# A change to a kernel

A Trainium2 kernel in raw Bass for eight cores. Each change is traced through the code before it is run; then its result is given, and at the end why.

## The inputs

From the reference program:

~~~python
kernel_name = 'mk_macaron_d2_jaxref_r4_f19e78'
~~~

The reference program's inputs, by name, type and shape, before any split over the cores:

~~~text
L0_attn_x: float32 [2, 2048, 256]
L0_attn_q_w: float32 [256, 256]
L0_attn_k_w: float32 [256, 256]
L0_attn_v_w: float32 [256, 256]
L0_attn_Wq: float32 [16, 16, 16]
L0_attn_Wk: float32 [16, 16, 16]
L0_attn_g_w: float32 [256, 256]
L0_attn_g_b: float32 [256]
L0_attn_base_decay_logits: float32 [16, 16]
L0_attn_out_w: float32 [256, 256]
L0_attn_out_b: float32 [256]
L0_attn_ln_g: float32 [256]
L0_attn_ln_b: float32 [256]
L0_ffn_Win: float32 [256, 64]
L0_ffn_bin_: float32 [64]
L0_ffn_W1: float32 [64, 16]
L0_ffn_b1: float32 [64, 16]
L0_ffn_W2: float32 [64, 16]
L0_ffn_b2: float32 [64]
L0_ffn_Wout: float32 [64, 256]
L0_ffn_bout: float32 [256]
L1_attn_Wq: float32 [256, 256]
L1_attn_Wk: float32 [256, 256]
L1_attn_Wv: float32 [256, 256]
L1_attn_Wo: float32 [256, 256]
L1_attn_bo: float32 [256]
L1_ffn_wqkv: float32 [2, 256, 1536]
L1_ffn_q_scale: float32 [2, 64]
L1_ffn_k_scale: float32 [2, 64]
L1_ffn_wo: float32 [2, 512, 256]
L1_ffn_ln_g: float32 [2, 256]
L1_ffn_ln_b: float32 [2, 256]
L1_ffn_w1: float32 [2, 256, 1364]
L1_ffn_b1: float32 [2, 1364]
L1_ffn_w2: float32 [2, 682, 256]
L1_ffn_b2: float32 [2, 256]
~~~

## The kernel

This version passes the check below. Parts that the changes do not touch are left out, as marked.

~~~python
from contextlib import ExitStack
import numpy as np
import concourse.bass as bass
from concourse import mybir
ACT = mybir.ActivationFunctionType
ALU = mybir.AluOpType
AX_X = mybir.AxisListType.X
F32 = mybir.dt.float32
BF16 = mybir.dt.bfloat16
F32R = mybir.dt.float32r
I32 = mybir.dt.int32
P = 128
NCORES = 8
BATCHES = 2
B, T, D = 1, 2048, 256
NT = B * T // P
WT = T // P
# ... lines 18 to 20 left out
NG = NT // G
EPS = 1e-5
QT = 6
QN = QT * P
# ... lines 25 to 30 left out
def pipeline(units, unroll, stages, each_step=None):
    def program(eng):
        last_lag = max(lag for lag, _ in stages)
        for n in range(units + last_lag):
            for lag, stage in stages:
                if 0 <= n - lag < units:
                    stage(n - lag, (n - lag) % unroll)
            if each_step:
                each_step(n)
    return program
def after_first(n):
    return n > 0
def wait_reuse(eng, sem, unit, depth, per=1):
    if unit >= depth:
        eng.wait_ge(sem, (unit - (depth - 1)) * per)
def wait_apart(eng, *waits):
    for sem, count in waits:
        if count > 0:
            eng.wait_ge(sem, count)
# ... lines 50 to 62 left out
    def __init__(self, sb, name, g=G):
# ... lines 64 to 69 left out
    def __init__(self, S, name="ln"):
# ... lines 71 to 74 left out
        at = (n * b.g + j) * D
# ... lines 76 to 88 left out
        at = (n * b.g + j) * D
        nc.vector.tensor_scalar(z[:, p if slot is None else slot, j, :], x[:, at:at + D], b.mean_var[:, p, j, 0:1],
                                b.rstd[:, p, j:j + 1], ALU.subtract, ALU.mult).then_inc(z_ready, 1)
class KanWeights:
    NF, MT = 64, 8
    LOADS = 6
    def __init__(self, nc, c, c_early, w):
        sb = lambda name, shape, dt=F32: c.enter_context(nc.sbuf_tensor("kan_" + name, shape, dt))
        sb_early = lambda name, shape: c_early.enter_context(nc.sbuf_tensor("kan_" + name, shape, F32))
        NF, MT = self.NF, self.MT
# ... lines 99 to 108 left out
    def load(self, eng, loaded):
        for to, src in self.copies:
            eng.dma_start(to, src).then_inc(loaded, 16)
def token_wise_kan(nc, x, ident, kan, consts, arrived=None, loaded=None, W=None, inner=None, prefetch=None):
    NF, MT = kan.NF, kan.MT
    with ExitStack() as c:
        sb = lambda name, shape, dt=F32: c.enter_context(nc.sbuf_tensor(f"ff{Sems.phases}_{name}", shape, dt))
        ps = lambda name, n: c.enter_context(nc.psum_tensor(f"ff{Sems.phases}_{name}", [P, n, 512], F32))
# ... lines 117 to 129 left out
        ps_t, ps_s, ps_b, ps_g, ps_o = ps("kan_pt", KD), ps("kan_ps", 1), ps("kan_pb", 2), ps("kan_pg", 1), ps("kan_po", 2)
        S = Sems(nc)
# ... lines 132 to 134 left out
        s_done, s_ready, split_a, split_ready = S("s_done"), S("s_ready"), S("split_a"), S("split_ready")
        spread_done, relu_done, g_halves, g_ready = S("spread_done"), S("relu_done"), S("g_done"), S("g_ready")
        out_done, x_done = S("out_done"), S("x_done")
        load = W.attention(S, 0, NG) if W else NoLoad()
# ... lines 139 to 142 left out
        with nc.Block() as block:
# ... lines 144 to 200 left out
            def _(act):
# ... lines 202 to 205 left out
                def turned(n, p):
                    wait_reuse(act, s_done, n, 2)
# ... lines 208 to 210 left out
                def s_out(n, p):
                    act.wait_ge(s_done, n + 1)
                    wait_reuse(act, split_ready, n, 2, 2)
                    nc.scalar.activation(s32[:, p, :], ps_s[:, 0, :], ACT.Identity, bias=b_in).then_inc(s_ready, 1)
                def relus(first, last):
                    def stage(n, p):
                        for j in range(first, last):
# ... lines 218 to 220 left out
                            nc.scalar.activation(h[:, j, :], ps_b[:, j % 2, :], ACT.Relu, bias=b1c[:, j:j + 1],
                                                 scale=w1c[:, j:j + 1]).then_inc(relu_done, 1)
# ... lines 223 to 226 left out
            def _(pe):
# ... lines 228 to 237 left out
                def project(n, p):
# ... lines 239 to 244 left out
                    last.then_inc(s_done, 1)
# ... lines 246 to 285 left out
class MemoryWeights:
    LOADS, SEL_LOADS = 8, 1
    def __init__(self, nc, c, w):
        sb = lambda name, shape, dt=F32: c.enter_context(nc.sbuf_tensor("mem_" + name, shape, dt))
# ... lines 290 to 303 left out
    def load(self, eng, loaded, sel_loaded):
        for to, src in self.copies:
            eng.dma_start(to, src).then_inc(loaded, 16)
        eng.dma_start(*self.sel_copy).then_inc(sel_loaded, 16)
def decay_memory(nc, x, ident, consts, w, loaded, sel_loaded):
    DH = 16
    with ExitStack() as c:
        sb = lambda name, shape, dt=F32: c.enter_context(nc.sbuf_tensor("mem_" + name, shape, dt))
# ... lines 312 to 316 left out
        with ExitStack() as c2:
            sb2 = lambda name, shape, dt=F32: c2.enter_context(nc.sbuf_tensor("mem_" + name, shape, dt))
            ps = lambda name, n: c2.enter_context(nc.psum_tensor("mem_" + name, [P, n, 512], F32))
# ... lines 320 to 336 left out
            with nc.Block() as block:
# ... lines 338 to 357 left out
                def _(act):
# ... lines 359 to 377 left out
                    def cast_sel(n, p):
                        if n == 0:
                            act.wait_ge(sel_loaded, 16)
                        some = slice(4 * n, 4 * n + 4)
                        nc.scalar.activation(w.sel[:, some, :], w.sel_f[:, some, :], ACT.Identity).then_inc(sel_cast, 1)
# ... lines 383 to 436 left out
                def _(pe):
# ... lines 438 to 477 left out
                    order = []
# ... lines 479 to 491 left out
def memory_scan(nc, q_r, k_g, v_p, decay, w):
    NC = T // GT
    UN = 4 * NC
    with ExitStack() as c:
        sb = lambda name, shape, dt=F32: c.enter_context(nc.sbuf_tensor("scan_" + name, shape, dt))
        ps = lambda name, n: c.enter_context(nc.psum_tensor("scan_" + name, [P, n, 512], F32))
# ... lines 498 to 502 left out
        S = Sems(nc)
# ... lines 504 to 582 left out
def memory_out(nc, x, consts, y, z, w):
    g, BANKS = 2, 4
    ng = NT // g
    with ExitStack() as c:
        sb = lambda name, shape, dt=F32: c.enter_context(nc.sbuf_tensor("mo_" + name, shape, dt))
# ... lines 588 to 590 left out
        ps_o = c.enter_context(nc.psum_tensor("mo_po", [P, BANKS, g * D], F32))
        S = Sems(nc)
        out_done, h_done, t2_done, x_done = (S(name) for name in ("out_done", "h_done", "t2_done", "x_done"))
        s = LnSems(S)
        with nc.Block() as block:
# ... lines 596 to 610 left out
            def _(dve):
# ... lines 612 to 625 left out
                def scale(n, p):
# ... lines 627 to 643 left out
MT = 6
# ... lines 645 to 649 left out
        self.size = size
        self.before = [sum(size[:n]) for n in range(len(size) + 1)]
# ... lines 652 to 670 left out
class LateNorm:
# ... lines 672 to 680 left out
        at = tile_at(self.first + tile)
        return self.inner[:, at:at + P], self.late[:, tile * P:(tile + 1) * P]
    def stats(self, dve, n, p):
        nc, groups = self.nc, self.groups
        dve.wait_ge(self.shifted[n], 32 * groups.size[n])
# ... lines 686 to 691 left out
    def scale(self, pool, n, p):
        ln_scale(self.nc, pool, self.ln, self.s, self.consts, n, p, self.groups.before[n + 1], self.groups.size[n])
class EnterInner:
# ... lines 695 to 706 left out
    def scale(self, pool, n, p):
# ... lines 708 to 724 left out
    own, before = n % 3, (n - 1) % 3
    return min(own, before), max(own, before), 2 if n == 0 else 0 if own < before else 1
class WeightLoad:
    COLS, RING = 512, 3
    def __init__(self, nc, S, stage, tag, matrices, steps):
        self.nc, self.stage, self.pieces = nc, stage, []
# ... lines 731 to 740 left out
    def issue(self, sp, n):
        for i, r, _, _, src in self.of_step(n):
            wait_reuse(sp, self.low_ready, i, self.RING)
            sp.dma_start(self.stage[:, r, :], src).then_inc(self.arrived[r], 16)
    def high(self, act, n):
        for i, r, high, _, _ in self.of_step(n):
            act.wait_ge(self.arrived[r], i // self.RING * 16 + 16)
# ... lines 748 to 757 left out
        self.stage = c.enter_context(nc.sbuf_tensor("lw_stage", [P, WeightLoad.RING, WeightLoad.COLS], F32))
# ... lines 759 to 770 left out
def window_attention(nc, inner, ident, consts, w, W, layer, masks, first, nt, skip, late, shifted, groups, norm):
    L_TURN, L_PROJ, L_QK, L_ATT, L_LATE = 0, 1, 2, 3, 4
# ... lines 773 to 775 left out
    with ExitStack() as c:
        sb = lambda name, shape, dt=F32: c.enter_context(nc.sbuf_tensor(tag + name, shape, dt))
# ... lines 778 to 801 left out
        ps = lambda name: c.enter_context(nc.psum_tensor(tag + name, [P, 512], F32))
        ps_qk = [ps("ps_q"), ps("ps_k")]
        ps_s = [ps("ps_s0"), ps("ps_s1")]
# ... lines 805 to 807 left out
        S = Sems(nc)
        load = W.mlp(S, layer, nt - 1)
        table_arrived = [S(f"table_in{i}") for i in range(3)]
        loaded, cleared, table_ready = S("loaded"), S("cleared"), S("table_ready")
# ... lines 812 to 817 left out
        s_done, max_done, nmx_ready, exp_done = S("s_done"), S("max_done"), S("nmx_ready"), S("exp_done")
        rsum_ready, p_turned, pT_ready = S("rsum_ready"), S("p_turned"), S("pT_ready")
        p_ready = [S("p_ready_first"), S("p_ready_second")]
        pv_done, oT_high, oT_low, wo_done, inner_done = (
# ... lines 822 to 828 left out
        with nc.Block() as block:
# ... lines 830 to 856 left out
            def _(pool):
                for part in hT:
                    nc.gpsimd.memset(part[:, 0, 1, 0:1].bitcast(F32), 0.0).then_inc(cleared, 1)
                for part in kT:
                    nc.gpsimd.memset(part[:, :, 2, :].bitcast(F32), 0.0).then_inc(cleared, 1)
                nc.gpsimd.memset(v[:, 3, :], 0.0).then_inc(cleared, 1)
# ... lines 863 to 885 left out
            def _(act):
# ... lines 887 to 894 left out
                def copy_v(n, u):
                    act.wait_ge(v_done, n + 1)
                    wait_reuse(act, pv_done, n - skip, 3, 4)
# ... lines 898 to 904 left out
                def turned_qk(n, u):
                    if n == 0:
                        act.wait_ge(cleared, 5)
                    wait_reuse(act, s_done, n - skip, 1, 2)
# ... lines 909 to 913 left out
                def exps(half):
                    def stage(n, u):
                        act.wait_ge(nmx_ready, (n - skip) * 2 + half + 1)
                        for hd in range(4 * half, 4 * half + 4):
                            nc.scalar.activation(pr[:, hd, :], pr[:, hd, :], ACT.Exp,
                                                 bias=nmx[:, u % 2, hd:hd + 1],
                                                 accum_out=sums[:, u % 2, hd:hd + 1]).then_inc(exp_done, 1)
                    return stage
                def normalise_first(n, u):
                    act.wait_ge(rsum_ready, (n - skip) * 2 + 1)
                    for hd in range(4):
                        nc.scalar.activation(pr[:, hd, :], pr[:, hd, :], ACT.Identity,
                                             scale=rsum[:, u % 2, hd:hd + 1]).then_inc(p_ready[0], 1)
                def p_out(*js):
                    def stage(n, u):
                        for j in js:
                            act.wait_ge(p_turned, (n - skip) * 4 + j + 1)
                            wait_reuse(act, pv_done, (n - skip) * 4 + j, 2)
# ... lines 932 to 934 left out
                def o_high(n, u):
                    act.wait_ge(pv_done, (n - skip) * 4 + 4)
# ... lines 937 to 944 left out
            def _(dve):
# ... lines 946 to 972 left out
                def sum_squares(n, u):
# ... lines 974 to 976 left out
                    nc.vector.reduce_sum(ss[:, u % 2, :], squares[:, :, :].rearrange("p i (h d) -> p (i h) d", h=HL),
                                         AX_X).then_inc(ss_done, 1)
# ... lines 979 to 992 left out
                def mask_max(half):
                    def stage(n, u):
# ... lines 995 to 997 left out
                        dve.wait_ge(s_done, (n - skip) * 2 + half + 1)
                        if n > skip:
                            dve.wait_ge(p_turned, (n - skip - 1) * 4 + 2 * half + 2)
                        for hd in range(4 * half, 4 * half + 4):
                            nc.vector.tensor_tensor_reduce(
                                out=pr[:, hd, :], in0=ps_s[hd % 2][:, hd // 2 % 2 * 256:hd // 2 % 2 * 256 + 256],
                                in1=mask[:, which, :], scale=1.0, scalar=-3.4e38, op0=ALU.add, op1=ALU.max,
                                accum_out=mx[:, u % 2, hd:hd + 1]).then_inc(max_done, 1)
                        dve.wait_ge(max_done, (n - skip) * 8 + 4 * half + 4)
                        some = slice(4 * half, 4 * half + 4)
# ... lines 1008 to 1010 left out
                def invert_sums(half):
                    def stage(n, u):
                        some = slice(4 * half, 4 * half + 4)
                        dve.wait_ge(exp_done, (n - skip) * 8 + 4 * half + 4)
                        nc.vector.reciprocal(rsum[:, u % 2, some], sums[:, u % 2, some]).then_inc(rsum_ready, 1)
                    return stage
                def normalise_second(n, u):
                    dve.wait_ge(rsum_ready, (n - skip) * 2 + 2)
                    for hd in range(4, 8):
                        nc.vector.tensor_scalar(pr[:, hd, :], pr[:, hd, :], rsum[:, u % 2, hd:hd + 1], None,
                                                ALU.mult).then_inc(p_ready[1], 1)
# ... lines 1022 to 1032 left out
            def _(pe):
                def turn_h(n, u):
                    if n > L_LATE + skip:
                        pe.wait_ge(inner_done, n - skip - L_LATE)
# ... lines 1037 to 1042 left out
                def project(i, out, done):
                    def stage(n, u):
                        if i == 0:
                            if n == 0:
                                pe.wait_ge(cleared, 2)
# ... lines 1048 to 1051 left out
                        if i == 2:
                            pe.wait_ge(hT_low, min(n + 2, nt) * 2)
                            wait_reuse(pe, inner_done, n - skip, L_LATE - L_PROJ + 1)
# ... lines 1055 to 1058 left out
                def turn_qk(n, u):
                    pe.wait_ge(qk_ready, n + 1)
                    wait_reuse(pe, qk_low, n, 1, 2)
                    wait_reuse(pe, max_done, n - skip, 1, 8)
# ... lines 1063 to 1067 left out
                def scores(half):
                    def stage(n, u):
                        if half == 0:
                            if n == skip:
                                pe.wait_ge(cleared, 5)
                            pe.wait_ge(qk_low, n * 2 + 2)
                        else:
                            pe.wait_ge(max_done, (n - skip) * 8 + 4)
# ... lines 1076 to 1082 left out
                        last.then_inc(s_done, 1)
                    return stage
                def turn_p(*js):
                    def stage(n, u):
                        for j in js:
                            pe.wait_ge(p_ready[j // 2], (n - skip) * 4 + j % 2 * 2 + 2)
# ... lines 1089 to 1098 left out
                def weigh(*js):
                    def stage(n, u):
                        if js[0] == 0:
                            pe.wait_ge(v_ready, n + 1)
                            wait_reuse(pe, oT_low, n - skip, 1)
                        low, high, _ = key_slots(n)
                        windows = (n, n) if n == 0 else (n, n - 1) if n % 3 == low else (n - 1, n)
                        for j in js:
                            pe.wait_ge(pT_ready, (n - skip) * 4 + j + 1)
                            for slot in range(2):
                                vs = windows[slot] % 4 if n or slot == 0 else 3
                                for e in range(2):
                                    hd = 2 * j + e
                                    last = nc.tensor.matmul(ps_o[DL * e:DL * e + DL, j * P:(j + 1) * P],
                                                            v[:, vs, hd * DL:(hd + 1) * DL], pT[:, j % 2, 2 * e + slot, :],
                                                            start=(slot == 0), stop=(slot == 1))
                            last.then_inc(pv_done, 1)
                    return stage
# ... lines 1117 to 1124 left out
                tiles([
                    (L_PROJ, project(0, ps_qk[0], q_done)), (L_ATT, scores(0)), (L_LATE, turn_p(2, 3)),
                    (L_TURN, turn_h), (L_PROJ, project(1, ps_qk[1], k_done)), (L_LATE, weigh(2, 3)),
                    (L_ATT, scores(1)), (L_PROJ, project(2, ps_hv, v_done)), (L_ATT, turn_p(0, 1)),
                    (L_LATE, times_wo), (L_QK, turn_qk), (L_ATT, weigh(0, 1))])(pe)
# ... lines 1130 to 1133 left out
        last = nc.tensor.matmul(out, lhs, rhs, start=(i == 0), stop=(i == len(pairs) - 1))
    return last
def gated_mlp(nc, inner, ident, consts, w, W, layer, following, first, groups, late, norm, finish):
    ng, g = len(groups.size), max(groups.size)
    gt, half = g * P, (g + 1) // 2
    width = lambda n: groups.size[n] * P
    HID = 682
    LAST, A_ROW = HID - (MT - 1) * P, P // 2
    RING = MT + MT // 2
    tag = f"gm{Sems.phases}_"
    with ExitStack() as c:
        sb = lambda name, shape, dt=F32: c.enter_context(nc.sbuf_tensor(tag + name, shape, dt))
        ps = lambda name, n: c.enter_context(nc.psum_tensor(tag + "ps_" + name, [P, n, 512], F32))
# ... lines 1147 to 1155 left out
        u_cut = [sb(f"u_{part}", [P, RING, gt], F32R) for part in ("high", "low")]
        ps_t, ps_g, ps_a, ps_o = ps("t", KD), ps("g", 2), ps("a", 2), ps("o", half)
        S = Sems(nc)
        cols_in = S("cols_in")
        load = W.attention(S, following, ng + 1) if following is not None else NoLoad()
# ... lines 1161 to 1165 left out
        ring = lambda n, m: (n * MT + m) % RING
        u_slot = lambda m: m % 3 if m < MT - 1 else 3
        at = lambda n, j: tile_at(first + groups.before[n] + j)
        with nc.Block() as block:
            @block.sync
            def _(sp):
# ... lines 1172 to 1178 left out
                for n in range(ng + 5):
                    load.issue(sp, n)
# ... lines 1181 to 1185 left out
            def _(pool):
                nc.gpsimd.memset(u_[:, 3, :], 1.0).then_inc(ones_set, 1)
                pipeline(ng, 2, [(0, lambda n, p: norm.scale(pool, n, p) if n else None)])(pool)
            @block.vector
            def _(dve):
# ... lines 1191 to 1199 left out
                def normalise(n, p):
                    wait_reuse(dve, z_turned, n, 2)
                    dve.wait_ge(norm.s.rstd, n + 1)
                    for j in range(groups.size[n]):
# ... lines 1204 to 1231 left out
                def residual(n, p):
                    for j in range(groups.halves[n]):
                        dve.wait_ge(out_done, groups.halves_before[n] + j + 1)
                        many = min(2, groups.size[n] - 2 * j) * D
                        here = inner[:, at(n, 2 * j):at(n, 2 * j) + many]
                        nc.vector.tensor_tensor(here, ps_o[:, j, 0:many], here, ALU.add).then_inc(inner_done, 1)
                def add_half(n, p):
# ... lines 1239 to 1241 left out
                    nc.vector.scalar_tensor_tensor(xs, inner[:, at(n, 0):at(n, 0) + groups.size[n] * D], 0.5, xs, ALU.mult,
                                                   ALU.add).then_inc(added, 1)
                pipeline(ng, 2, [(1, normalise), (2, gate(0, MT // 2)), (1, cut_z), (0, stats),
                                 (2, gate(MT // 2, MT)), (3, residual)] + ([(4, add_half)] if finish else []),
                         lambda n: load.low(dve, n - 1))(dve)
            @block.scalar
            def _(act):
                act.wait_ge(cols_in, 16)
                nc.scalar.activation(gelu_table[:, :], consts[:, 0, 0:1], ACT.Gelu)
                def turned(n, p):
# ... lines 1252 to 1254 left out
                    for k in range(KD):
                        nc.scalar.activation(zT[:, k, 0:width(n)], ps_t[:, k, 0:width(n)], ACT.Identity, scale=cols[:, k:k + 1],
# ... lines 1257 to 1260 left out
                def gelus(first, last):
                    def stage(n, p):
                        for m in range(first, last + 1):
# ... lines 1264 to 1272 left out
                            if m > first:
                                act.wait_ge(u_ready, n * MT + m)
                                if n * MT + m - 1 >= RING:
                                    act.wait_ge(out_done, groups.halves_before[(n * MT + m - 1 - RING) // MT + 1])
# ... lines 1277 to 1279 left out
                pipeline(ng, 2, [(2, gelus(0, MT // 2)), (1, turned), (2, gelus(MT // 2, MT))],
                         lambda n: load.high(act, n - 1))(act)
            @block.tensor
            def _(pe):
                def turn(n, p):
                    wait_reuse(pe, zT_ready, n, 1, KD)
                    pe.wait_ge(z_ready, 2 * groups.before[n + 1])
                    turn_group(nc, ps_t, z, ident, p, groups.size[n]).then_inc(z_turned, 1)
# ... lines 1288 to 1302 left out
                def outwards(n, p):
# ... lines 1304 to 1306 left out
                    for t in range(groups.size[n]):
# ... lines 1308 to 1310 left out
                        if t % 2 == 1 or t == groups.size[n] - 1:
                            last.then_inc(out_done, 1)
                pipeline(ng, 2, [(2, hidden(0, MT // 2)), (1, turn), (3, outwards), (2, hidden(MT // 2, MT))])(pe)
        S.close()
HF, DF = 16, 16
NU = B * HF
CUTS = 2
PAIR_ROWS = ((0, 2), (1, 1))
DEPTH_S = DF * sum(many for _, many in PAIR_ROWS)
UPPER = P // 2
class FullWeights:
    def __init__(self, nc, c):
        self.wo = c.enter_context(nc.sbuf_tensor("full_wo", [P, KD, D], F32))
        self.bo = c.enter_context(nc.sbuf_tensor("full_bo", [P, D], F32))
def attention_inputs(nc, x, x_own, ident, consts, w, q_parts, k_parts, v_all, x_dram, x_stored, own, full, wo_in):
    rows_own, rows_dram = own
    tiles = [G] * NG + [QG] * (QT // QG)
    units = len(tiles)
    before = [sum(tiles[:u]) for u in range(units + 1)]
# ... lines 1330 to 1332 left out
    PAIRS = NT // 2
    with ExitStack() as c:
        sb = lambda name, shape, dt=F32: c.enter_context(nc.sbuf_tensor("ai_" + name, shape, dt))
        ps = lambda name, n: c.enter_context(nc.psum_tensor("ai_ps_" + name, [P, n, 512], F32))
# ... lines 1337 to 1342 left out
        S = Sems(nc)
# ... lines 1344 to 1352 left out
        with nc.Block() as block:
            @block.sync
            def _(sp):
# ... lines 1356 to 1366 left out
                pipeline(units, 2, [(0, store)])(sp)
# ... lines 1368 to 1371 left out
            def _(pool):
                def scale(u, p):
                    ln_scale(nc, pool, ln, s, consts, u, p, before[u + 1], tiles[u])
                def gather(u, p):
# ... lines 1376 to 1378 left out
                    for t in range(2 * u, min(2 * u + 2, QT)):
# ... lines 1380 to 1382 left out
                pipeline(units, 2, [(0, scale), (0, gather)])(pool)
            @block.scalar
            def _(act):
# ... lines 1386 to 1397 left out
                def v_out(pair):
                    to_v = v_all[:, :].rearrange("p (h t d) -> p t h d", h=HF, t=WT)
                    act.wait_ge(v_done, pair + 1)
                    for j in range(2):
                        nc.scalar.activation(to_v[:, 2 * pair + j, :, :],
                                             ps_v[:, pair % 2, j * D:(j + 1) * D].rearrange("p (h d) -> p h d", h=HF),
                                             ACT.Identity).then_inc(v_ready, 1)
                pipeline(units, 2, [(1, turned), (2, tops), (2, early_pair(v_out))])(act)
                for pair in range(EARLY, PAIRS):
                    v_out(pair)
            @block.vector
            def _(dve):
                def statistics(u, p):
                    if u == NG:
                        dve.wait_ge(gathered, 16 * QT)
# ... lines 1413 to 1423 left out
                def cut(u, p):
                    for m in range(2):
                        at = u * 2 + m
                        dve.wait_ge(top_ready, at + 1)
                        top, low = (parts[:, p, m, i, 0:width(u)] for i in range(CUTS))
                        nc.vector.tensor_tensor(low, ps_q[:, 2 * p + m, 0:width(u)], top,
                                                ALU.subtract).then_inc(low_ready, 1)
                pipeline(units, 2, [(1, normalise), (0, statistics), (3, cut)])(dve)
            @block.tensor
            def _(pe):
# ... lines 1434 to 1446 left out
                                                    wp[:, k, 1 if is_key(u) else 0, m * P:(m + 1) * P],
                                                    zT[:, k, first_col(u):first_col(u) + width(u)],
                                                    start=(k == 0), stop=(k == KD - 1))
                        last.then_inc(qk_done, 1)
                def v_products(pair):
                    if pair >= 2:
                        pe.wait_ge(v_ready, (pair - 1) * 2)
                    for j in range(2):
                        for k in range(KD):
                            last = nc.tensor.matmul(ps_v[:, pair % 2, j * D:(j + 1) * D],
                                                    zT[:, k, (2 * pair + j) * P:(2 * pair + j + 1) * P], wp[:, k, 2, :],
                                                    start=(k == 0), stop=(k == KD - 1))
                    last.then_inc(v_done, 1)
                pipeline(units, 2, [(1, turn), (2, products), (2, early_pair(v_products))])(pe)
                for pair in range(EARLY, PAIRS):
                    v_products(pair)
        S.close()
EARLY = 4
def early_pair(each):
    def stage(u, p):
        if 2 <= u < 2 + EARLY:
            each(u - 2)
    return stage
def attention_heads(nc, ident, q_parts, k_parts, v_all, o_all):
# ... lines 1471 to 1488 stand in the diff
        num = sb("num", [P, QH])
# ... lines 1490 to 1497 stand in the diff
        cleared, va_ready, m_done, max_done = (S(y) for y in ("cleared", "va_ready", "m_done", "max_done"))
        top_ready = S("top_ready")
        m2_high, m2_low, m2T_ready, m_placed = S("m2_high"), S("m2_low"), S("m2T_ready"), S("m_placed")
# ... lines 1501 to 1507 stand in the diff
                def load(n, u, at, arrived):
                    for part, many in PAIR_ROWS:
                        rows = slice(at, at + DF * many)
                        sp.dma_start(k_st[rows, u, :], k_parts[n, 0:many, :, :].rearrange("i d t -> (i d) t")).then_inc(
                            arrived, 16)
                        sp.dma_start(q_st[rows, u, :], q_parts[n, part, :, :].unsqueeze(0).to_broadcast(
# ... lines 1514 to 1525 stand in the diff
                    for a in range(4):
                        sp.dma_start(q_st[DEPTH_S:DEPTH_S + CUTS, u, :].rearrange(
                            "p (t a j) -> p t a j", t=QT, a=4)[:, :, a, :],
                            m2T[32 * a:32 * a + CUTS, :, :]).then_inc(m_placed, 16)
                pipeline(NU, 2, [(2, load_exp), (0, load_max), (2, place_max)])(sp)
            @block.gpsimd
            def _(pool):
                for i, (area, value) in enumerate(((m2[:, :, :].bitcast(F32), 0.0), (k_st[32:64, :, :], 1.0), (va[:, :, :, :], 1.0))):
                    if i:
                        pool.wait_ge(cleared, i)
                    nc.gpsimd.memset(area, value).then_inc(cleared, 1)
                pool.wait_ge(cleared, 3)
                def copy_v(n, u):
                    wait_apart(pool, (pv_done, (n - 1) * (WT // 2)))
                    nc.gpsimd.tensor_copy(va[:, u, :, 0:DF], v_all[:, n * (WT * DF):(n + 1) * (WT * DF)].rearrange(
                        "p (t d) -> p t d", t=WT)).then_inc(va_ready, 1)
                def finish_eps(n, u):
                    pool.wait_ge(sum_done, n + 1)
                    nc.gpsimd.tensor_scalar(den[:, 0, :, :], o_sum[:, :, :, DF], 1e-8, None, ALU.add).then_inc(den_step, 1)
                def finish(n, u):
                    pool.wait_ge(den_step, n * 2 + 2)
                    to = o_all[:, :].rearrange("p (c j r) -> p j c r", c=2, j=3)[:, :, :, n * DF:(n + 1) * DF]
                    nc.gpsimd.tensor_tensor(to, o_sum[:, :, :, 0:DF], den[:, 1, :, :].unsqueeze(3).to_broadcast([P, 3, 2, DF]),
                                            ALU.mult).then_inc(o_done, 1)
                pipeline(NU, 2, [(L_EXP, copy_v), (L_OUT, finish_eps), (L_OUT, finish)])(pool)
            @block.scalar
            def _(act):
                def max_high(n, u):
                    act.wait_ge(top_ready, n + 1)
                    wait_reuse(act, m2T_ready, n, 1)
                    nc.scalar.activation(m2[:, :, 0], mtop[:, u, :], ACT.Identity, scale=-1.0).then_inc(m2_high, 1)
# ... lines 1557 to 1574 stand in the diff
                def finish_sum(n, u):
                    dve.wait_ge(num_turned, n + 1)
                    wait_reuse(dve, o_done, n, 1)
                    nc.vector.tensor_copy(o_odd[:, :, :, :], turned[:, :, 1, :, 0:DF + 1]).then_inc(odd_done, 1)
                    dve.wait_ge(odd_done, n + 1)
                    nc.vector.tensor_tensor(o_sum[:, :, :, :], turned[:, :, 0, :, 0:DF + 1], o_odd[:, :, :, :],
                                            ALU.add).then_inc(sum_done, 1)
                def finish_inverse(n, u):
                    dve.wait_ge(den_step, n * 2 + 1)
                    nc.vector.reciprocal(den[:, 1, :, :], den[:, 0, :, :]).then_inc(den_step, 1)
# ... lines 1585 to 1599 stand in the diff
                    dve.wait_ge(m2_high, n + 1)
                    nc.vector.scalar_tensor_tensor(m2[:, :, 1], mtop[:, u, :], -1.0, m2[:, :, 0], ALU.mult,
                                                   ALU.subtract).then_inc(m2_low, 1)
                def turn_max(n, u):
                    dve.wait_ge(m2_low, n + 1)
# ... lines 1605 to 1613 stand in the diff
                    t, ch = divmod(i, KC)
# ... lines 1615 to 1640 stand in the diff
                    def stage(n, u):
# ... lines 1642 to 1653 stand in the diff
                def turn_out(n, u):
                    pe.wait_ge(num_ready, n + 1)
                    for j in range(3):
# ... lines 1657 to 1672 stand in the diff
    with ExitStack() as c:
        sb = lambda name, shape, dt=F32: c.enter_context(nc.sbuf_tensor("ao_" + name, shape, dt))
        ps = lambda name, n: c.enter_context(nc.psum_tensor("ao_ps_" + name, [P, n, 512], F32))
        wo, bo = full.wo, full.bo
        oT = sb("oT", [P, 2, KD, 2 * P])
        out = sb("out", [P, 4, 2 * D])
        ps_t, ps_o = ps("t", 2 * KD), ps("o", 2 * B)
        S = Sems(nc)
        enter = EnterInner(nc, sb, S, x, inner, consts, 2)
        keep = sb("keep", [P, 1])
        keep_in = S("keep_in")
        o_turned, oT_ready, out_done, out_ready, x_done = (
            S(y) for y in ("o_turned", "oT_ready", "out_done", "out_ready", "x_done"))
        with nc.Block() as block:
            @block.sync
            def _(sp):
                sp.dma_start(keep[:, :], keep_first).then_inc(keep_in, 16)
            @block.gpsimd
            def _(pool):
                enter.clear()
                pipeline(QT // 2, 2, [(0, lambda n, p: enter.scale(pool, n, p))])(pool)
            @block.tensor
            def _(pe):
                pe.wait_ge(wo_in, 32)
                def turn(n, p):
# ... lines 1698 to 1714 left out
                pipeline((QT // 2), 2, [(1, project), (0, turn)])(pe)
            @block.scalar
            def _(act):
# ... lines 1718 to 1722 left out
                pipeline((QT // 2), 2, [(0, turned), (1, lambda n, p: enter.apply(act, n, p))])(act)
            @block.vector
            def _(dve):
                dve.wait_ge(wo_in, 32)
                def add(n, p):
# ... lines 1728 to 1734 left out
                    for b in range(B):
                        xs = x[:, (b * WT + n * 2) * D:(b * WT + n * 2 + 2) * D]
# ... lines 1737 to 1741 left out
                pipeline(QT // 2, 2, [(0, add), (0, enter_stats)])(dve)
# ... lines 1743 to 1747 left out
def build(nc, ins, out):
    Sems.phases = 0
    x_stored, out_stored = nc.alloc_semaphore("x_stored"), nc.alloc_semaphore("out_stored")
    with ExitStack() as c:
        rows_own = c.enter_context(nc.sbuf_tensor("rows_own", [P, QT], I32))
        ident = c.enter_context(nc.sbuf_tensor("identity", [P, P], F32))
        consts = c.enter_context(nc.sbuf_tensor("consts", [P, 3, 16], F32))
        x = c.enter_context(nc.sbuf_tensor("x_tiles", [P, NT * D], F32))
# ... lines 1756 to 1758 left out
        q_parts = nc.dram_tensor("q_parts", [NU, CUTS, DF, QN], F32).ap()
        k_parts = nc.dram_tensor("k_parts", [NU, CUTS, DF, T], F32).ap()
        c_memory = c.enter_context(ExitStack())
        kan = KanWeights(nc, c, c_memory, of("k_"))
        memory = MemoryWeights(nc, c_memory, of("m_"))
        S_memory, S = Sems(nc), Sems(nc)
# ... lines 1765 to 1767 left out
        with nc.Block() as block:
# ... lines 1769 to 1776 left out
            def _(act):
                kan.load(act, kan_loaded)
# ... lines 1779 to 1783 left out
        token_wise_kan(nc, x, ident, kan, consts, arrived, kan_loaded,
                       prefetch=lambda sp: memory.load(sp, memory_loaded, sel_loaded))
# ... lines 1786 to 1789 left out
        W = LocalWeights(nc, c, of("l_"))
        inner = c.enter_context(nc.sbuf_tensor("inner", [P, (NT + 1) * D], F32))
# ... lines 1792 to 1794 left out
        x_own = c.enter_context(nc.sbuf_tensor("x_own", [P, QT * D], F32))
        with ExitStack() as c_full:
            o_all = c_full.enter_context(nc.sbuf_tensor("o_all", [P, QT * D], F32))
            v_all = c_full.enter_context(nc.sbuf_tensor("v_all", [P, NU * WT * DF], F32))
# ... lines 1799 to 1806 left out
        local_transformer(nc, x_own, inner, ident, consts, {**of("l_"), "table": ins["l_table_own"]}, W,
                          [ins["l_mask_own"], ins["l_mask"]], QT, HALO_TILES, OWN_GROUPS, rows(out), out_stored, False)
# ... lines 1809 to 1856 left out
    last = 5 * P
# ... lines 1858 to 1876 left out
def rotary_table(first, tiles):
# ... lines 1878 to 1885 left out
    scale = base[None, :] ** power[:, None]
    scale = np.concatenate([scale, scale], 1)
    sign = np.where(np.arange(64) < 32, -1, 1).astype(f)
    cos, sin = np.cos(angle), np.sin(angle) * sign
    table = np.stack([np.stack([f(8) * cos * scale, cos / scale], 1), np.stack([f(8) * sin * scale, sin / scale], 1)], 1)
# ... lines 1891 to 1895 left out
    own, before = np.where(j <= i, 0, far), np.where(j >= i, 0, far)
# ... lines 1897 to 1901 left out
def shares():
    halo = 2 * (P + 2)
    per_batch = NCORES // BATCHES
    starts = [0] + [OUT_TILES * P + k * (QN - halo) for k in range(per_batch - 1)]
    ends = starts[1:] + [T]
    firsts = [-HALO_TILES * P] + [min(start - halo, T - QN) for start in starts[1:]]
    assert all(end - first <= QN for first, end in zip(firsts, ends))
# ... lines 1909 to 1917 left out
def own_arrays(x, batch, first):
    rows_own = np.maximum(first + np.arange(QN, dtype=np.int32), 0).reshape(QT, P).T
    return {"x": x[batch], "rows_own": rows_own, "l_table_own": rotary_table(first, QT),
            "l_mask_own": window_mask("none before" if first < 0 else "before"),
            "keep_first": np.full((P, 1), 0 if first < 0 else 1, np.float32)}
def kernel(**inputs):
# ... lines 1924 to 1929 left out
    for batch, first, _, _ in shares():
        own = {**shared, **own_arrays(inputs["L0_attn_x"], batch, first)}
        in_maps.append({f"in_{name}_dram": np.ascontiguousarray(a) for name, a in own.items()})
# ... lines 1933 to 1936 left out
    r = run_bass_kernel_spmd(nc, in_maps, core_ids=list(range(NCORES)))
# ... lines 1938 to 1940 left out
~~~

## The check

Each version is built for the chip and then run in the instruction-level simulator with its race detector on. The run must end, and the outputs must be finite and agree with the reference within bounds. A version can fail by a data race, a semaphore race, a deadlock, NaN or inf, wrong values, a read of memory that it has not written, or a refusal by the build. The simulator fills memory that was never written with NaN and refuses most reads of bytes that still belong to an earlier tile. The race detector takes semaphore waits and drains, with what follows from them, as order. Queue order serves between TensorE's matmuls and transposes, except in the row-tile case below; on another engine it does not order a compute instruction's write after an earlier compute instruction's read, whatever the distance. It also counts as data races, when nothing orders them, two engines on one PSUM bank and 32-partition quadrant, reads included; two matmuls from different row tiles of one tiling mode into one bank and quadrant; and two Pool instructions in which different Q7 cores both read or both write the same 16 partitions, the cores being counted from each operand's start partition. A wait on an engine's compute instruction covers its earlier compute instructions. Most reads of SBUF or PSUM bytes last written under another tensor's name are refused, padding included.

## Change 1, to the kernel above

~~~diff
--- before.py
+++ after.py
@@ -1471,18 +1471,16 @@
     COLS = 512
     KC = T // COLS
     QH = QN // 2
-    NM, PAIRS = QT * KC, QT * KC // 2
-    NX = WT * QN // COLS
+    NM = QT * KC
     PM = 8
-    RING = PM * QN // COLS
     EXP_ROWS, MAX_ROWS = slice(0, DEPTH_S + CUTS), slice(UPPER, UPPER + DEPTH_S)
     with ExitStack() as c:
         sb = lambda name, shape, dt=F32: c.enter_context(nc.sbuf_tensor("ah_" + name, shape, dt))
         q_st = sb("q_st", [P, 2, QN])
         k_st = sb("k_st", [P, 2, T])
         va = sb("va", [P, 2, WT, 32])
-        pm = sb("pm", [P, PM * QN])
-        mpart = sb("mpart", [P, 2, QT, KC // 2])
+        pm = sb("pm", [P, PM, QN])
+        mpart = sb("mpart", [P, 2, QT, KC])
         mtop = sb("mtop", [P, 2, QT])
         m2 = sb("m2", [P, QT, 32], F32R)
         m2T = sb("m2T", [P, QT, 32])
@@ -1490,8 +1488,8 @@
         o_sum = sb("o_sum", [P, 3, 2, DF + 1])
         o_odd = sb("o_odd", [P, 3, 2, DF + 1])
         den = sb("den", [P, 2, 3, 2])
-        ps_m = [c.enter_context(nc.psum_tensor(f"ah_ps_m{i}", [P, 2, COLS], F32)) for i in range(2)]
-        ps_s = [c.enter_context(nc.psum_tensor(f"ah_ps_s{i}", [P, COLS], F32)) for i in range(3)]
+        ps_m = [c.enter_context(nc.psum_tensor(f"ah_ps_m{i}", [P, COLS], F32)) for i in range(3)]
+        ps_s = [c.enter_context(nc.psum_tensor(f"ah_ps_s{i}", [P, 2, COLS], F32)) for i in range(2)]
         ps_o = c.enter_context(nc.psum_tensor("ah_ps_o", [P, COLS], F32))
         S = Sems(nc)
         max_in, exp_in = [S(f"max_in{i}") for i in range(2)], [S(f"exp_in{i}") for i in range(2)]
@@ -1501,7 +1499,7 @@
         s_done, p_ready, pv_done, num_ready = (S(y) for y in ("s_done", "p_ready", "pv_done", "num_ready"))
         num_turned, odd_done, sum_done, den_step, o_done = S("num_turned"), S("odd_done"), S("sum_done"), S("den_step"), S("o_done")
         L_MAX, L_PLACE, L_EXP, L_LATE, L_OUT = 0, 1, 1, 2, 2
-        LATE = 9
+        LATE = 6
         with nc.Block() as block:
             @block.sync
             def _(sp):
@@ -1514,12 +1512,12 @@
                             [many, DF, QN])).then_inc(arrived, 16)
                         at += DF * many
                 def load_max(n, u):
+                    wait_reuse(sp, m_done, n, 2, NM)
+                    load(n, u, UPPER, max_in[u])
+                def load_exp(n, u):
                     if n == 0:
                         sp.wait_ge(cleared, 3)
-                    wait_reuse(sp, m_done, n, 2, PAIRS)
-                    load(n, u, UPPER, max_in[u])
-                def load_exp(n, u):
-                    wait_reuse(sp, s_done, n, 2, NX)
+                    wait_reuse(sp, s_done, n, 2, WT)
                     load(n, u, 0, exp_in[u])
                 def place_max(n, u):
                     sp.wait_ge(m2T_ready, n + 1)
@@ -1557,18 +1555,18 @@
                 def exps(first, last):
                     def stage(n, u):
                         for i in range(first, last):
-                            act.wait_ge(s_done, n * NX + i + 1)
-                            wait_apart(act, (pv_done, (n * NX + i - RING) // 3 + 1))
-                            nc.scalar.activation(pm[:, i % RING * COLS:(i % RING + 1) * COLS], ps_s[i % 3][:, :], ACT.Exp,
-                                                 scale=DF ** -0.5).then_inc(p_ready, 1)
+                            act.wait_ge(s_done, n * WT + i + 1)
+                            wait_apart(act, (pv_done, (n * WT + i - PM) // 2 + 1))
+                            nc.scalar.activation(pm[:, i % PM, :].rearrange("p (a t) -> p a t", a=2),
+                                                 ps_s[i % 2][:, :, 0:QH], ACT.Exp, scale=DF ** -0.5).then_inc(p_ready, 1)
                     return stage
                 def numerators(n, u):
                     act.wait_ge(pv_done, (n + 1) * (WT // 2))
                     wait_reuse(act, num_turned, n, 1)
                     nc.scalar.activation(num[:, :], ps_o[:, 0:QH], ACT.Identity).then_inc(num_ready, 1)
-                pipeline(NU, 2, [(L_LATE, exps(NX - LATE, NX - LATE + 1)), (L_PLACE, max_high),
-                                 (L_LATE, exps(NX - LATE + 1, NX)), (L_EXP, exps(0, 3)), (L_OUT, numerators),
-                                 (L_EXP, exps(3, NX - LATE))])(act)
+                pipeline(NU, 2, [(L_LATE, exps(WT - LATE, WT - LATE + 1)), (L_PLACE, max_high),
+                                 (L_LATE, exps(WT - LATE + 1, WT)), (L_EXP, exps(0, 2)), (L_OUT, numerators),
+                                 (L_EXP, exps(2, WT - LATE))])(act)
             @block.vector
             def _(dve):
                 turned = ps_o[:, 0:QH].rearrange("p (j e c r) -> p j e c r", j=3, e=2, c=2)
@@ -1585,15 +1583,13 @@
                 def maxima(first, last):
                     def stage(n, u):
                         for i in range(first, last):
-                            dve.wait_ge(m_done, n * PAIRS + i + 1)
+                            dve.wait_ge(m_done, n * NM + i + 1)
                             if i == 0:
                                 wait_reuse(dve, top_ready, n, 2)
-                            nc.vector.reduce_max(mpart[:, u, i // 2, i % 2:i % 2 + 1],
-                                                 ps_m[i % 2][:, :, :].rearrange("p a k -> p (a k)"),
-                                                 AX_X).then_inc(max_done, 1)
+                            nc.vector.reduce_max(mpart[:, u, i // KC, i % KC:i % KC + 1], ps_m[i % 3][:, :], AX_X).then_inc(max_done, 1)
                     return stage
                 def top(n, u):
-                    dve.wait_ge(max_done, n * PAIRS + PAIRS)
+                    dve.wait_ge(max_done, n * NM + NM)
                     wait_reuse(dve, m2_low, n, 2)
                     nc.vector.reduce_max(mtop[:, u, :], mpart[:, u, :, :], AX_X).then_inc(top_ready, 1)
                 def max_low(n, u):
@@ -1605,9 +1601,9 @@
                     wait_reuse(dve, m_placed, n, 1, 4 * 16)
                     nc.vector.transpose(m2T[:, :, :].rearrange("p t j -> p (t j)"),
                                         m2[:, :, :].rearrange("p t j -> p (t j)").bitcast(F32)).then_inc(m2T_ready, 1)
-                pipeline(NU, 2, [(L_MAX, maxima(0, 1)), (L_PLACE, max_low), (L_PLACE, turn_max), (L_MAX, maxima(1, 7)),
-                                 (L_OUT, finish_sum), (L_MAX, maxima(7, 9)), (L_OUT, finish_inverse),
-                                 (L_MAX, maxima(9, PAIRS)), (L_MAX, top)])(dve)
+                pipeline(NU, 2, [(L_MAX, maxima(0, 2)), (L_PLACE, max_low), (L_PLACE, turn_max), (L_MAX, maxima(2, 14)),
+                                 (L_OUT, finish_sum), (L_MAX, maxima(14, 18)), (L_OUT, finish_inverse),
+                                 (L_MAX, maxima(18, NM)), (L_MAX, top)])(dve)
             @block.tensor
             def _(pe):
                 def for_max(i):
@@ -1615,26 +1611,20 @@
                     def stage(n, u):
                         if i == 0:
                             pe.wait_ge(max_in[u], (n // 2 + 1) * 16 * 2 * len(PAIR_ROWS))
-                        if i % 2 == 0:
-                            wait_reuse(pe, max_done, n * PAIRS + i // 2, 2)
-                        mm = nc.tensor.matmul(ps_m[i // 2 % 2][:, i % 2, :], q_st[MAX_ROWS, u, t * P:(t + 1) * P].bitcast(F32R),
-                                              k_st[MAX_ROWS, u, ch * COLS:(ch + 1) * COLS].bitcast(F32R), start=True, stop=True)
-                        if i % 2 == 1:
-                            mm.then_inc(m_done, 1)
-                    return stage
-                def for_exp(i):
+                        wait_reuse(pe, max_done, n * NM + i, 3)
+                        nc.tensor.matmul(ps_m[i % 3][:, :], q_st[MAX_ROWS, u, t * P:(t + 1) * P].bitcast(F32R),
+                                         k_st[MAX_ROWS, u, ch * COLS:(ch + 1) * COLS].bitcast(F32R), start=True,
+                                         stop=True).then_inc(m_done, 1)
+                    return stage
+                def for_exp(t):
                     def stage(n, u):
-                        if i == 0:
+                        if t == 0:
                             pe.wait_ge(exp_in[u], (n // 2 + 1) * 16 * 2 * len(PAIR_ROWS))
                             pe.wait_ge(m_placed, (n + 1) * 4 * 16)
-                        wait_reuse(pe, p_ready, n * NX + i, 3)
-                        at = 0
-                        while at < COLS:
-                            t, q = divmod(i * COLS + at, QN)
-                            size = min(COLS - at, QN - q)
-                            last = nc.tensor.matmul(ps_s[i % 3][:, at:at + size], k_st[EXP_ROWS, u, t * P:(t + 1) * P].bitcast(F32R),
-                                                    q_st[EXP_ROWS, u, q:q + size].bitcast(F32R), start=True, stop=True)
-                            at += size
+                        wait_reuse(pe, p_ready, n * WT + t, 2)
+                        for a in range(2):
+                            last = nc.tensor.matmul(ps_s[t % 2][:, a, 0:QH], k_st[EXP_ROWS, u, t * P:(t + 1) * P].bitcast(F32R),
+                                                    q_st[EXP_ROWS, u, a * QH:(a + 1) * QH].bitcast(F32R), start=True, stop=True)
                         last.then_inc(s_done, 1)
                     return stage
                 def weigh(pair):
@@ -1642,12 +1632,12 @@
                         if pair == 0:
                             pe.wait_ge(va_ready, n + 1)
                             wait_reuse(pe, sum_done, n, 1)
-                        pe.wait_ge(p_ready, n * NX + 3 * pair + 3)
+                        pe.wait_ge(p_ready, n * WT + 2 * pair + 2)
                         for t in (2 * pair, 2 * pair + 1):
                             for a in range(2):
                                 at = 32 * (2 * (t % 2) + a)
                                 last = nc.tensor.matmul(ps_o[at:at + 32, 0:QH], va[:, u, t, :],
-                                                        pm[:, t % PM * QN + a * QH:t % PM * QN + (a + 1) * QH],
+                                                        pm[:, t % PM, a * QH:(a + 1) * QH],
                                                         start=(pair == 0), stop=(pair == WT // 2 - 1))
                         last.then_inc(pv_done, 1)
                     return stage
@@ -1657,16 +1647,18 @@
                         last = nc.tensor.transpose(ps_o[:, j * P:(j + 1) * P], num[:, j * P:(j + 1) * P], ident[:, :])
                     last.then_inc(num_turned, 1)
                 order = []
-                for j in range(NX):
-                    i = (j - LATE) % NX
+                for j in range(WT):
+                    t = (j - LATE) % WT
                     lag = L_EXP if j >= LATE else L_LATE
-                    order += [(lag, for_exp(i)), (L_MAX, for_max(j))]
-                    if i >= 8 and i % 3 == 2:
-                        order.append((lag, weigh((i - 8) // 3)))
-                    if i in (1, 2):
-                        order.append((L_OUT, weigh(WT // 2 - 3 + i)))
-                    if i == 4:
+                    some = list(range(j * NM // WT, (j + 1) * NM // WT))
+                    order += [(lag, for_exp(t)), (L_MAX, for_max(some[0]))]
+                    if t in (0, 1):
+                        order.append((L_OUT, weigh(WT // 2 - 2 + t)))
+                    if t == 2:
                         order.append((L_OUT, turn_out))
+                    if t >= 4 and t % 2 == 0:
+                        order.append((lag, weigh(t // 2 - 2)))
+                    order += [(L_MAX, for_max(i)) for i in some[1:]]
                 pipeline(NU, 2, order)(pe)
         S.close()
 def attention_out(nc, x, inner, ident, consts, full, wo_in, o_all, keep_first):
~~~

### Trace

**Step 1. The diff, hunk by hunk.**
- Constants: `NM` = 24, `PAIRS`, `NX` and `RING` go. `pm` becomes `[P, 8, 768]`. `mpart` becomes `[P, 2, 6, 4]`.
- PSUM: `ps_m` is three tensors of one bank, `ps_s` two tensors of two banks, `ps_o` one bank.
- `LATE` goes from 9 to 6.
- SP: the wait on `cleared` moves from `load_max` to `load_exp`. The reuse counts become `NM` and `WT`.
- ACT: `exps` reads `ps_s[i % 2][:, :, 0:QH]` and writes `pm[:, i % PM, :]`. The split points change.
- DVE: `maxima` reduces one bank at a time, and the stage splits become 2, 14 and 18.
- PE: `for_max` signals per matmul, `for_exp` goes per key tile, `weigh` counts two per pair, and the issue order is rebuilt.

**Step 2. Space and banks.** `pm` had 8·768 columns and still has them. `mpart` grows from 24 to 48 floats, which is 96 bytes per partition. PSUM is 3·1 + 2·2 + 1 = 8 banks, which just fits. A `ps_s` output is 384 fp32 inside one 512-column bank. Each `ps_m` output fills one bank. No matmul crosses a bank.

**Step 3. Maximum products.** For n=0, i=0,1,2 the PE writes `ps_m[0..2]` with no reuse wait. At i=3, `wait_reuse(pe, max_done, 3, 3)` asks for 1, so the reduction of bank 0 is finished. At n=1, i=0 the count is 24-2 = 22, and reduction 21 used 21%3 = 0, the same slot. Since 24 is divisible by 3, `i % 3` agrees with the running index. DVE waits for `n * NM + i + 1`. `i // KC, i % KC` covers 6×4 entries, and `top` reduces the last axis after 24(n+1). Query tile `t` matches `i // KC`. The values and the bank ownership hold.

**Step 4. Exponentials.** The PE waits for `p_ready` ≥ unit-1 before reusing a pair of banks: for unit 2 it needs 1, the exp of slot 0. ACT waits for `s_done` n·16+i+1. For `pm`, global i=8 asks for `pv_done` ≥ 1, and pair 0 read slots 0 and 1. i=9 also asks for 1, and i=10 asks for 2. For i=7 the expression is (-1)//2+1 = 0, so there is no wait and the slot is fresh. In unit 1, i=0 has global index 16 and asks for 5, i.e. pair 4, which read tiles 8 and 9 in slots 0 and 1. Correct. `weigh(pair)` waits for `n * WT + 2 * pair + 2`, covering both tiles it reads. The layout `"p (a t) -> p a t"` with a=2 gives 384 columns per half, matching `pm[:, t % PM, a * QH:(a + 1) * QH]`.

**Step 5. Could the new PE order deadlock?** With j=0..5, t=10..15 at lag 2; with j=6..15, t=0..9 at lag 1. `weigh(0)` comes at t=4, `weigh(5)` at t=14, and `weigh(6)` and `weigh(7)` at j=6 and 7 for the older unit. `turn_out` comes at j=8. ACT runs late 10, `max_high`, late 11..15, new 0 and 1, then `numerators`. That needs `weigh(7)`, which follows `for_exp(1)`, whose bank was freed by late exp 15. `turn_out` follows `for_exp(2)`, which needs new exp 0, ahead of `numerators` on ACT. The next `weigh(0)`, at j=10, needs `sum_done`, while DVE reaches `finish_sum` after maxima 0..13. By j=10 the PE has issued maxima 0..15 (10·24//16 = 15). No cycle arises. `finish_inverse` after maximum 17 holds nothing that PE awaits before issuing 16 and 17.

**Step 6. SP order.** Step 0 runs `load_max(0)`, step 1 `load_max(1)`, and step 2 `load_exp(0)`, `load_max(2)`, `place_max(0)`. `load_max(2)` asks for `m_done` ≥ 24, all of unit 0. `load_exp(2)` asks for `s_done` ≥ 16. Both protect slot 0. PE needs `place_max(0)` only in its own step 1, at `for_exp(0)`, and what leads to it needs of PE's step 1 only `for_max(0)` and `for_max(1)`, which PE issues ahead of `for_exp(0)`. There is no deadlock here.

**Step 7. Does the moved wait still protect `k_st`?** Pool clears `k_st[32:64]`. `load_max` writes rows 64..95 and 96..111, disjoint from it. `load_exp` writes 0..31 and 32..47, overlapping it, and it now begins with `sp.wait_ge(cleared, 3)` at n=0. Rows 48 and 49 of `k_st` keep the ones, and matmuls reading them follow `exp_in`. This area is closed by the moved line itself.

**Step 8. What else relied on that wait?** Pool's first memset is of `m2[:, :, :]`, all 32 columns of 6 tiles, raising `cleared` to 1. Its readers and writers elsewhere are:
- ACT `max_high`: `act.wait_ge(top_ready, n + 1)`, then a write of `m2[:, :, 0]`. `wait_reuse(act, m2T_ready, n, 1)` emits nothing at n=0.
- DVE `max_low`: waits for `m2_high`, writes `m2[:, :, 1]`.
- DVE `turn_max`: waits for `m2_low`, and transposes every column of `m2`.

Before the change the chain was `cleared` 3 → SP → `load_max(0)` → `max_in[0]` → PE → `m_done` → DVE → `max_done` → `top_ready` → ACT. Now `load_max(0)` issues with no wait. Does the chain still carry Pool anywhere? `for_max` at n=0, i=0 waits only on `max_in[0]`. `maxima` and `top` wait on `m_done`, `max_done` and reuse counts that are empty at n=0. None is a Pool increment.

**Step 9. Could another earlier instruction bring Pool's order to ACT?** ACT's list at step 0 has no active stage. At step 1, lag 2 is inactive, so `max_high(0)` is the first instruction on ACT, with no exponential before it. On DVE, `finish_sum` and `finish_inverse` have lag 2, so both come after `turn_max(0)`. PE's `va_ready` wait is in `weigh(0)`, in step 1 behind `for_exp(0)`, which itself needs `m_placed`. SP's wait on `cleared` sits ahead of `place_max(0)`, but that DMA consumes `m2T` after the transpose and cannot order the earlier `m2` writes. So the memset of `m2` and ACT's write of `m2[:, :, 0]` are unordered, and so are the memset and the DVE accesses. The Trainium skill's overview says engines run in parallel and synchronize only through semaphores. The memset's short duration gives no order.

**Step 10. Weighing.** The banks, ring counts, issue order and arithmetic of the rebuilt loops hold. The fault is the missing path from `cleared` to `m2` in unit 0. In practice the memset probably finishes first and the values come out right, but the race detector counts only waits. The forecast is a data race on `m2` between Pool's memset and ACT's `max_high(0)`, with DVE's `max_low` and `turn_max` exposed too.

Verdict before the run: it fails with a data race (chance of passing: 5 in 100).

### Result

The version failed with a data race.

~~~text
RaceCondition: Single-core race (core 0)
WRITE(ah_m2) without proper synchronization with prior op WRITE(ah_m2) which is Pool instruction #393, but this WRITE is only synchronized with Pool instructions through #392.
Prior Instruction I-16591 :  PL Memset out=[dt.float32@ah_m2_set:[[192, 128], [1, 192]]] mode=Const constant=0  update:S[cleared_16]++1
Current Instruction I-16694 : ACT Activation wait:S[top_ready_16]>=1 out=[dt.float32r@ah_m2_set:[[192, 128], [32, 6]]] in=[dt.float32@ah_mtop_set:[[12, 128], [1, 6]], 0, -1, 0] func=ActivationFunctionType.Identity  update:S[m2_high_16]++1
~~~

## Trying a fix

Steps 8 and 9 found this fault: Pool #393 (I-16591) is the first memset of `ah_m2`, and ACT I-16694 is `max_high(0)`, waiting only for `top_ready_16`. A wait for `cleared` ≥ 1 there also orders `max_low` and `turn_max`, through `m2_high` and `m2_low`.

~~~diff
--- before.py
+++ after.py
@@ -1550,4 +1550,6 @@
             def _(act):
                 def max_high(n, u):
+                    if n == 0:
+                        act.wait_ge(cleared, 1)
                     act.wait_ge(top_ready, n + 1)
                     wait_reuse(act, m2T_ready, n, 1)
~~~

The new wait puts the `m2` memset before ACT's first write, and DVE's two accesses follow ACT by semaphore. Pool waits for count 1 before the second memset, so later increments of `cleared` are ordered after the counted one. Pool's memsets wait for nothing outside Pool, so no deadlock arises. `k_st` and `va` keep their own waits. The remaining risk is a fault in the rebuilt loops that this race hid; their counts held in the trace. Chance of passing: 93 in 100.

The patched version passed the check.

The pass confirms that `act.wait_ge(cleared, 1)` closes the race on `m2`, and that the rebuilt loops hide no second fault in the simulator; the patched version was not run on a chip. The patch cures the fault. It gives up the freedom of `max_high(0)` to run before the first memset, and keeps SP's early `load_max(0)`. Putting `sp.wait_ge(cleared, 3)` back into `load_max` would also serve, but it takes back that part of the change.

## Why change 1 failed

The rule that decides the case is in the Trainium skill's overview: engines run in parallel and only semaphores join them. Before the change, SP's wait for the three memsets stood ahead of the first load of the maximum products, and every later access of `m2` descended from that load.

A chip has the same missing order. A memset that lands after the writes of `max_high(0)` and `max_low(0)` and before the transpose has read them would zero the high and low parts of the maxima. The loads, products and reductions ahead of `max_high(0)` do not rule that out, because none of them waits for Pool; it was not run on a chip.

The trace in hindsight. Steps 8 and 9 decided it and hold: they listed the accesses of `m2`, followed the unit 0 chain from `load_max(0)` to `top_ready` and found no Pool increment, nor any earlier ACT instruction in this phase that brings one. Step 10 says that the race detector counts only waits, while by the check it also takes drains as order; none joins Pool to ACT here. The recounts agree: 22 for `max_done` at n=1, 5 for `pv_done` at global index 16, `weigh(0)` at j=10 after maximum 15. The result confirms one pair of step 9, the memset against `max_high(0)`. The message does not name the DVE pairs; by the code they were unordered as well. The patched version's pass supports steps 2 to 7 on banks, ring counts and issue order in the simulator. The remark in step 10 that values would probably be right is a guess, which no run tested.

To carry over. When a wait moves from one stage to another, list every buffer that the awaited semaphore announces, and check that each first access by another engine still has a chain of waits back to it, not only the buffer that the new place protects.
